# A change to a kernel

A Trainium2 kernel in Tile. Each change is traced through the code before it is run; then its result is given, and at the end why.

## The inputs

From the reference program:

~~~python
kernel_name = 'mk_adaln_attn_ffn_d1_seqx_r4_c226a1'
~~~

The reference program's inputs, by name, type and shape:

~~~text
x: float32 [8, 512, 256]
cond_1024: float32 [8, 256]
L0_cond_gate_w: float32 [768, 4]
L0_cond_gate_b: float32 [4]
L0_cond_time_w: float32 [256, 8]
L0_cond_time_b: float32 [8]
L0_cond_ew1: float32 [4, 256, 1024]
L0_cond_eb1: float32 [4, 1024]
L0_cond_ew2: float32 [4, 1024, 256]
L0_cond_eb2: float32 [4, 256]
L0_cond_sw1: float32 [256, 1024]
L0_cond_sb1: float32 [1024]
L0_cond_sw2: float32 [1024, 256]
L0_cond_sb2: float32 [256]
L0_attn_Wq: float32 [256, 512]
L0_attn_Wk: float32 [256, 512]
L0_attn_Wv: float32 [256, 512]
L0_attn_betas: float32 [1, 8, 1, 64]
L0_attn_Wo: float32 [512, 256]
L0_cond2_w_q: float32 [256, 256]
L0_cond2_b_q: float32 [256]
L0_cond2_w_k: float32 [256, 256]
L0_cond2_b_k: float32 [256]
L0_cond2_w_v: float32 [256, 256]
L0_cond2_b_v: float32 [256]
L0_cond2_w_o: float32 [256, 256]
L0_cond2_b_o: float32 [256]
L0_cond2_w_f1: float32 [256, 1024]
L0_cond2_b_f1: float32 [1024]
L0_cond2_w_f2: float32 [1024, 256]
L0_cond2_b_f2: float32 [256]
L0_cond2_w_ada: float32 [256, 1536]
L0_cond2_b_ada: float32 [1536]
L0_ffn_wqkv: float32 [2, 256, 1536]
L0_ffn_q_scale: float32 [2, 64]
L0_ffn_k_scale: float32 [2, 64]
L0_ffn_wo: float32 [2, 512, 256]
L0_ffn_ln_g: float32 [2, 256]
L0_ffn_ln_b: float32 [2, 256]
L0_ffn_w1: float32 [2, 256, 1364]
L0_ffn_b1: float32 [2, 1364]
L0_ffn_w2: float32 [2, 682, 256]
L0_ffn_b2: float32 [2, 256]
~~~

## The kernel

This version passes the check below. Parts that the changes do not touch are left out, as marked.

~~~python
import itertools
import math
from contextlib import ExitStack
import numpy as np
import concourse.bass as bass
import concourse.tile as tile
from concourse import mybir
from concourse.masks import make_identity
from concourse._compat import with_exitstack
F32 = mybir.dt.float32
AF = mybir.ActivationFunctionType
ALU = mybir.AluOpType
AX = mybir.AxisListType
PSUM = bass.MemoryType.PSUM
P = 128
NB, SEQ, DIM = 8, 512, 256
NT = SEQ // P
NE, HID = 4, 1024
TOPK = 2
NFC = HID // P
HEAD, WRIST = SEQ // 3, 2 * (SEQ // 3)
AH, ADK, NSEG = 8, 64, 8
CH, CHD = 16, 16
LH, LDK = 8, 64
GHID = int(DIM * 4 * 2 / 3)
NGC = -(-GHID // P)
TAIL = GHID - (NGC - 1) * P
GATE_AT = 64
W1_COLS = 2 * (NGC - 1) * P + GATE_AT + TAIL
NEG = -1e30
# ... lines 31 to 38 stand in the diff
END_AT = 3
TILES_AHEAD = 3
# ... lines 41 to 50 left out
E_ROW = 4 * HID + NFC
# ... lines 52 to 54 left out
N_COLS = C_LAYER + 2 * LAYER_COLS
class Core:
# ... lines 57 to 63 stand in the diff
        n = in_.shape[0]
        self.nc.tensor.transpose(out, in_, self.ident[:n, :n])
HOLD, URGENT, BULK = "hold", "urgent", "bulk"
def persistent(k, pool):
    nc = k.nc
    k.X = pool.tile([P, NB * NT, DIM], F32, name="X")
# ... lines 70 to 75 stand in the diff
    k.cols = pool.tile([P, N_COLS], F32, name="cols")
class Beats:
    def __init__(self):
        self.live, self.now = [], 0
    def start(self, f, first=None):
        self.live.append([f, first])
    def advance(self, *others):
        live = [s for b in (self, *others) for s in b.live]
        for s in sorted(live, key=lambda s: (URGENT, None, BULK).index(s[1])):
            s[1] = next(s[0], HOLD)
        for b in (self, *others):
            b.live[:] = [s for s in b.live if s[1] is not HOLD]
            b.now += 1
    def until(self, *rest):
        while self.now % 8 in rest:
            yield
def load_first(k, A, wS):
    nc = k.nc
    x = lambda b, lo, hi: (
        k.X[:, b * NT + lo : b * NT + hi, :],
        A["x"][b].rearrange("(t p) d -> p t d", p=P)[:, lo:hi, :],
    )
    w = lambda i: (wS[:, i * HID : (i + 1) * HID], A["w_s"][:, i * HID : (i + 1) * HID])
    for i, eng in enumerate((nc.sync, nc.scalar)):
        for o, a in (
            x(0, 2 * i, 2 * i + 2), w(i), w(2 + i), *(x(b, 0, NT) for b in range(1 + i, NB, 2))
        ):
            eng.dma_start(out=o, in_=a)
def mixture(k, A, pw, wS):
    nc, tc = k.nc, k.tc
    beats = Beats()
    segs = ((0, HEAD), (HEAD, WRIST), (WRIST, SEQ))
    with tc.tile_pool(name="a", bufs=2, side="right") as p, tc.tile_pool(
        name="aps", bufs=1, space=PSUM
    ) as ps:
        def bank(name):
            return ps.tile([P, SEQ], F32, tag="bank", name=name, bufs=4)
# ... lines 113 to 289 left out
        py, todo = {}, []
        def second(b, j, fc, hT):
            w2 = (wS if j < 0 else wR[b, j])[:, 2 * HID : 4 * HID]
            w2 = w2.rearrange("p (f d) -> p f d", f=NFC)
            last = j == TOPK - 1 and fc == NFC - 1
            for oc in range(2):
                k.mm(py[b][oc], w2[:, fc, oc * P : (oc + 1) * P], hT, j < 0 and fc == 0, last)
            if last:
                for oc in range(2):
                    for i, (lo, hi) in enumerate(segs):
                        nc.vector.tensor_scalar(
                            k.ccT[:, b, oc, lo:hi],
                            py[b][oc][:, lo:hi],
                            bias[:, oc, b, i : i + 1],
                            None,
                            ALU.add,
                        )
        def first(b, j, fc):
            w = wS if j < 0 else wR[b, j]
            w1 = w[:, : 2 * HID].rearrange("p (c f) -> p c f", c=2)
            ph = bank("ph")
            hT = p.tile([P, SEQ], F32, tag="hT", name="hT", bufs=4)
            for kc in range(2):
                k.mm(ph, w1[:, kc, fc * P : (fc + 1) * P], k.ccT[:, b, kc, :], kc == 0, kc == 1)
            nc.scalar.activation(
                hT, ph, AF.Gelu_apprx_tanh, bias=w[:, 4 * HID + fc : 4 * HID + fc + 1]
            )
            if j >= 0:
                nc.vector.tensor_mul(hT, hT, wm[b][:, j, :])
            todo.append((b, j, fc, hT))
# ... lines 320 to 323 left out
        for _ in transposed(0):
            pass
        beats.start(gating())
        for n, (b, j) in enumerate(order):
            if j < 0:
                py[b] = [ps.tile([P, SEQ], F32, tag="py", name="py", bufs=4) for _ in range(2)]
            for fc in range(NFC):
# ... lines 331 to 343 left out
                first(b, j, fc)
                beats.advance()
                if len(todo) > 2:
                    second(*todo.pop(0))
# ... lines 348 to 363 stand in the diff
            out=gate[:, 0, :], in_=A["betas"].to_broadcast([P, AH * ADK])
        )
        nc.scalar.activation(gate[:, 0, :], gate[:, 0, :], AF.Sigmoid)
        nc.vector.tensor_scalar(gate[:, 1, :], gate[:, 0, :], -1.0, 1.0, ALU.mult, ALU.add)
# ... lines 368 to 378 left out
        qT, kT, sqT = (p.tile([P, np_, SEQ], F32, name=n) for n in ("qT", "kT", "sqT"))
        sk = p.tile([P, NT, AH * ADK], F32, name="sk")
        def project(b):
            xT = k.ccT[:, b]
            n = 2 * np_
            pps, es, sks, tps = {}, {}, {}, {}
            for j in range(n + 5):
                i = j - 1
                if 0 <= i < n:
                    dst = (qT if i >= np_ else kT)[:, i % np_, :]
                    nc.scalar.copy(dst, pps.pop(i))
                i = j - 5
                if 0 <= i < np_:
                    nc.scalar.copy(
                        sk[:, :, i * P : (i + 1) * P],
                        tps.pop(i).rearrange("p (t f) -> p t f", t=NT),
# ... lines 395 to 401 stand in the diff
                if 0 <= i < n:
                    e = es.pop(i)
                    if i >= np_:
                        dst = sqT[:, i % np_, :]
                    else:
                        dst = sks[i] = e
# ... lines 408 to 411 left out
                if 0 <= i < np_:
                    tp = tps[i] = bank("skt")
                    skT = sks.pop(i)
                    for t in range(NT):
                        k.tr(tp[:, t * P : (t + 1) * P], skT[:, t * P : (t + 1) * P])
                if j < n:
                    w = wq if j >= np_ else wk
                    f = slice(j % np_ * P, (j % np_ + 1) * P)
# ... lines 420 to 428 stand in the diff
            for kc in range(2):
                k.mm(pp, xT[:, kc, t * P : (t + 1) * P], wv[:, kc, :], kc == 0, kc == 1)
            yield URGENT
            v = p.tile([P, AH * ADK], F32, tag="v", name="v", bufs=2)
            nc.scalar.copy(v, pp)
            yield BULK
            v2 = v.rearrange("p (a h d) -> p a h d", a=np_, h=2)
# ... lines 436 to 445 left out
        def increments(j):
# ... lines 447 to 460 left out
            def add():
                for s in segs:
                    for a2 in range(2):
                        pairs = slice(2 * a2, 2 * a2 + 2)
                        for rows, o, i in ((slice(0, 64), 0, 0), (slice(64, P), 65, 64)):
                            nc.vector.tensor_add(
                                st[rows, s + 1, pairs, o : o + 65],
                                st[rows, s, pairs, o : o + 65],
                                incs[a2][s % 2][rows, :, i : i + 65],
# ... lines 470 to 477 stand in the diff
                if add:
                    add()
                sc = [bank("sc")[:, : np_ * 64].rearrange("p (a j) -> p a j", a=np_) for _ in range(2)]
                for pair in range(np_):
                    for half in range(2):
                        s = slice(t * P + 64 * half, t * P + 64 * half + 64)
                        for h in range(2):
                            r = slice(64 * h, 64 * h + 64)
                            k.mm(
                                sc[h][64 * half : 64 * half + 64, pair, :],
                                qT[r, pair, s],
# ... lines 489 to 496 stand in the diff
                        sb[:, h], sc[h], mx[:, h].unsqueeze(2).to_broadcast([P, np_, 64])
                    )
                nd = [bank("nd").rearrange("p (a f) -> p a f", a=2) for _ in range(2)]
                for pair in range(np_):
# ... lines 501 to 524 left out
        def attend(b, t, sb, att):
# ... lines 526 to 533 left out
            tps = [bank("prT").rearrange("p (h j) -> p h j", h=4) for _ in range(2)]
# ... lines 535 to 540 left out
            dot = [
                bank("dot")[:, : 4 * 65].rearrange("p (h j) -> p h j", h=4) for _ in range(2)
            ]
            for h in range(AH):
# ... lines 545 to 551 stand in the diff
                nc.vector.tensor_mul(
                    d[:, hs], dot[i][:, :, :64], rl[:, hs].unsqueeze(2).to_broadcast([P, 4, 64])
# ... lines 554 to 559 left out
            tp = bank("attT")
# ... lines 561 to 567 stand in the diff
            for c in range(4):
                k.mm(o, attT[:, c, :], wo[:, c, :], c == 0, c == 3)
            yield URGENT
# ... lines 571 to 588 stand in the diff
        )
# ... lines 590 to 598 stand in the diff
    for i in range(3):
# ... lines 600 to 605 left out
    for _ in rsqrt_steps(nc, x, y, t):
# ... lines 607 to 615 left out
class Norms:
# ... lines 617 to 623 stand in the diff
        c, r = self.new(w, f"{tag}c"), self.new(w, f"{tag}r")
        nc.vector.tensor_scalar_max(c, n2, EPS * EPS)
        if w <= NT:
            nc.gpsimd.tensor_tensor(r, c, self.k.mhalf.to_broadcast([P, w]), ALU.pow)
# ... lines 628 to 636 left out
    def shorten(self, n2, by=1.0, tag="sh"):
        _, r = yield from self.inverse(n2, tag)
# ... lines 639 to 663 left out
def modulated(nm, xs, sh, sc, v, junk):
    nc = nm.k.nc
    bn, mv = nm.new(NT * 6, "bn"), nm.new(NT * 2, "mv")
    bn = bn.rearrange("p (t c) -> p t c", t=NT)
    mv = mv.rearrange("p (t c) -> p t c", t=NT)
    for t in range(NT):
        nc.vector.bn_stats(bn[:, t, :], xs[t])
        nc.vector.bn_aggr(mv[:, t, :], bn[:, t, :])
        if t == 1:
            yield
    mean, var = mv[:, :, 0], mv[:, :, 1]
    x2 = nm.pool.tile([P, NT], F32, tag=f"{nm.name}_x2", name="x2", bufs=4)
    stt = nc.vector.scalar_tensor_tensor
    stt(x2, mean, float(DIM), mean, ALU.mult, ALU.mult)
    stt(x2, var, float(DIM), x2, ALU.mult, ALU.add)
    g = None
    for i, g in enumerate(returned(nm.log(x2))):
        if i == 2:
            for t in range(2):
                stt(v[:, t, :], xs[t], mean[:, t : t + 1], sc, ALU.subtract, ALU.mult)
        if g is None:
            yield
    a = nm.new(NT, "ln_a")
    r = nm.new(NT, "ln_r")
    nc.vector.tensor_mul(a, g, g)
    nc.vector.tensor_mul(a, a, var)
    nc.vector.tensor_scalar_add(a, a, 1e-6)
    nc.gpsimd.tensor_tensor(r, a, nm.k.mhalf.to_broadcast([P, NT]), ALU.pow)
    yield
    for t in range(2, NT):
        stt(v[:, t, :], xs[t], mean[:, t : t + 1], sc, ALU.subtract, ALU.mult)
    yield
    nc.vector.tensor_mul(r, r, g)
# ... lines 697 to 713 stand in the diff
        for t in range(NT):
            k.tr(tps[kc][:, t * P : (t + 1) * P], v[:, t, kc * P : (kc + 1) * P])
    yield URGENT
# ... lines 717 to 736 stand in the diff
                u[:, t, lo:hi], pp, f[:, t : t + 1], b_qkv[:, lo:hi], ALU.mult, ALU.add
            )
        if i < len(halves):
# ... lines 740 to 746 stand in the diff
    cf = yield from nm.shorten(u2, BETA_RATIO)
    c2 = nm.new(NT * 3, "c2")
    nc.vector.tensor_mul(c2, cf, cf)
    h3 = h2.rearrange("p (s h) -> p s h", h=CH)
    wide = lambda a: a.unsqueeze(2).to_broadcast([P, NT * 3, CH])
    nc.vector.tensor_mul(h3, h3, wide(c2))
    yield
    fh = yield from nm.shorten(h2)
# ... lines 755 to 824 stand in the diff
                tp = bank("flip")
                for t in range(NT):
                    k.tr(tp[:, t * P : (t + 1) * P], src[:, t, kc * P : (kc + 1) * P])
                yield URGENT
                nc.vector.tensor_copy(out[:, kc, :], tp)
        def sums(xs, u, gate, acc, evict, ready):
            u2, a2, xa = acc
            made, left = {}, [NT]
            def rest():
# ... lines 834 to 855 left out
        def joined(nm, xs, x2, u, acc):
# ... lines 857 to 881 left out
            for t in range(NT + 1):
# ... lines 883 to 887 left out
                if t < NT:
                    nc.scalar.activation(xs[t], xs[t], AF.Copy, scale=e[:, t : t + 1])
# ... lines 890 to 933 stand in the diff
                    )
                if jt == NT - 1:
                    start(finish(g, oT))
# ... lines 937 to 982 left out
        def middle(b):
# ... lines 984 to 987 left out
            for t in range(NT + 1):
# ... lines 989 to 994 left out
                if t < NT:
                    sq = p.tile([P, D], F32, tag="sqm", name="sqm")
# ... lines 997 to 1006 left out
            for i in range(2):
                ts = slice(2 * i, 2 * i + 2)
                o3 = o[:, ts, :].rearrange("p t (h d) -> p (t h) d", d=CHD)
                w2c = w[:, 2 * i * CH : 2 * (i + 1) * CH]
# ... lines 1011 to 1017 stand in the diff
            def project():
                for t in range(NT):
                    pps[t] = bank("wo")[:, :D]
# ... lines 1021 to 1026 left out
            next(pr)
            yield
# ... lines 1029 to 1034 stand in the diff
            nm, xs = norms[f"e{b % 2}"], tiles(b)
# ... lines 1036 to 1043 stand in the diff
                nc.scalar.activation(v[:, t, :], v[:, t, :], AF.Copy, scale=f[:, t : t + 1])
            yield
            vT = p.tile([P, 2, SEQ], F32, tag="vT", name="vT")
            yield from flip(v, vT)
            uT = p.tile([P, NFC, SEQ], F32, tag="uT", name="uT")
            sq = p.tile([P, SEQ], F32, tag="sqs", name="sqs")
            pps, sqs, f2, made, summed = {}, {}, {}, [], []
            acc = [nm.new(NT, f"j_{i}") for i in ("u2", "a2", "xa")]
            def f1():
                for fc in range(NFC + 1):
# ... lines 1054 to 1058 left out
                    if fc < NFC:
                        pp = pps[fc] = bank("f1")
# ... lines 1061 to 1106 left out
            for _ in sums(xs, v, gate, acc, evict, lambda t: t in f2):
                next(pr, None)
# ... lines 1109 to 1132 stand in the diff
        until_heads.close()
        layers.open_attention()
        i, even = PROJECT_AT - 8 * TILES_AHEAD, True
        while beats.live or waiting:
            if waiting:
                start(end(waiting.pop(0)))
# ... lines 1139 to 1145 left out
        until_end.close()
        layers.open_rest()
        while layers.beat(i):
# ... lines 1149 to 1183 stand in the diff
    def load_w1(l):
        m = 4 * D + 2 * W1_COLS
        w1 = W["w1", l] = p2.tile([P, 2, W1_COLS], F32, tag="w1", name="w1")
# ... lines 1187 to 1189 left out
    def load_w2(l):
# ... lines 1191 to 1193 left out
            out=w2, in_=A["w_d"][l][:, m:].rearrange("p (c f) -> p c f", c=NGC)
        )
# ... lines 1196 to 1214 stand in the diff
        load_w1(0)
        load_w2(0)
        C["g"] = p2.tile([P, NGC, SEQ], F32, name="g")
# ... lines 1218 to 1221 left out
    def project(m):
        n, t = divmod(m, NT)
        l, b = divmod(n, NB)
        wqkv, rot = W["qkv", l], W["rot", l]
        hT, kT = C["hT"], C["kT"]
        tp = bank("hTp")[:, : 2 * P].rearrange("p (c n) -> p c n", c=2)
        for kc in range(2):
# ... lines 1229 to 1232 left out
        def project_to(i):
            o = bank("qkv"[i])
            for kc in range(2):
                k.mm(
                    o,
                    hT[:, kc, 1 - kc + t * P : 1 - kc + (t + 1) * P],
                    wqkv[:, kc, i * I : (i + 1) * I],
                    kc == 0,
                    kc == 1,
# ... lines 1242 to 1254 stand in the diff
            yield URGENT
            cs = slice(i * I, (i + 1) * I)
            nc.scalar.copy(qk[:, cs], o)
# ... lines 1258 to 1269 left out
        nc.scalar.copy(v, o)
        nc.scalar.activation(sq[:, I:], qk[:, I:], AF.Square)
        nc.gpsimd.tensor_mul(y2[:, :, :, half:], x[:, :, :, :half], tab(1, half, LDK))
# ... lines 1273 to 1279 stand in the diff
            pass
        yield
        nc.vector.tensor_add(t1, t1, t2)
        k1 = t1[:, I:].rearrange("p (h d) -> p h d", h=LH)
        nc.vector.tensor_mul(
            k1, k1, rn[:, LH:].unsqueeze(2).to_broadcast([P, LH, LDK])
# ... lines 1286 to 1292 stand in the diff
                k.tr(tps[i][:, c, :], t1[:, i * I + c * P : i * I + (c + 1) * P])
        yield URGENT
        nc.scalar.copy(qT, tps[0])
        nc.vector.tensor_copy(kT[:, :, t * P : (t + 1) * P], tps[1])
    def attend(m):
        n, t = divmod(m, NT)
        l, b = divmod(n, NB)
        qT, kT, rn, wo = S.pop(("qT", m)), C["kT"], S.pop(("rn", m)), W["wo", l]
# ... lines 1301 to 1304 left out
        win = C["win"][:, (2 - nw) * P :]
# ... lines 1306 to 1367 left out
        for half in range(2):
# ... lines 1369 to 1375 left out
            for i in range(nw):
                dst = prT[:, 4 * (half * nw + i) : 4 * (half * nw + i + 1)]
# ... lines 1378 to 1383 left out
        for pair in range(np_):
            for w in range(nw):
                for i in range(2):
                    h = 2 * pair + i
                    k.mm(
                        po[64 * i : 64 * i + 64, pair, :],
                        S["v", m + 1 - nw + w][:, h * LDK : (h + 1) * LDK],
                        prT[:, h * nw + w, :],
                        w == 0,
# ... lines 1393 to 1399 stand in the diff
        for c in range(4):
            k.mm(pp, oT[:, c, :], wo[:, c, :], c == 0, c == 3)
        yield URGENT
        y = k.X[:, b * NT : (b + 1) * NT, :]
        nc.vector.tensor_add(y[:, t, :], y[:, t, :], pp)
        if t == 0:
# ... lines 1406 to 1408 left out
            S["bn", n] = sm.tile([P, NT, 2, 6], F32, tag="bn", name="bn")
            S["mv", n] = sm.tile([P, NT, 2], F32, tag="mv", name="mv")
# ... lines 1411 to 1416 left out
        for _ in range(SHIFT_BEATS):
# ... lines 1418 to 1422 left out
    def ffn(n):
# ... lines 1424 to 1451 left out
        for kc in range(2):
# ... lines 1453 to 1491 left out
        pp = hidden("agt", 2 * (NGC - 1) * P, gr.stop)
# ... lines 1493 to 1499 left out
        for t in range(NT):
# ... lines 1501 to 1513 left out
            if l == 1:
# ... lines 1515 to 1517 left out
                eng = nc.sync if t % 2 else nc.scalar
# ... lines 1519 to 1521 left out
    def beat(i):
        m, r = divmod(i, 8)
        if r == 0 and 0 <= m < nt:
            beats.start(attend(m), BULK)
# ... lines 1526 to 1532 stand in the diff
    k = Core(tc)
    dram = ctx.enter_context(tc.tile_pool(name="dram", bufs=1, space=bass.MemoryType.DRAM))
    k.ada = dram.tile([NB, 6 * DIM], F32, name="ada")
    k.x1 = dram.tile([NB, SEQ, DIM], F32, name="x1d")
    persistent(k, ctx.enter_context(tc.tile_pool(name="keep", bufs=1)))
    ctx.enter_context(tc.manual_schedule())
# ... lines 1539 to 1560 stand in the diff
    out = np.zeros((c * P, n), w.dtype)
    out[:r] = w
# ... lines 1563 to 1565 left out
def _shape_constants():
    f32 = np.float32
    c = {}
    tok = np.arange(SEQ)
# ... lines 1570 to 1581 left out
    rot = np.stack(
        [
            np.stack([8.0 * dup(np.cos(fr) * sc), dup(np.cos(fr) / sc)], 1),
            np.stack([8.0 * neg(np.sin(fr) * sc), neg(np.sin(fr) / sc)], 1),
        ],
        1,
# ... lines 1588 to 1609 left out
    qkv = lambda s: [f("cond2", f"{s}_{n}") for n in "qkv"]
# ... lines 1611 to 1649 left out
def kernel(**inputs):
# ... lines 1651 to 1653 left out
    arrays, A = {}, {}
    for n, a in _pack({n: np.asarray(v) for n, v in inputs.items()}).items():
        arrays[f"in_{n}_dram"] = a
        A[n] = nc.dram_tensor(
# ... lines 1658 to 1664 left out
~~~

## The check

Each version is built for the chip and then run in the instruction-level simulator with its race detector on. The run must end, and the outputs must be finite and agree with the reference within bounds. A version can fail by a data race, a semaphore race, a deadlock, NaN or inf, wrong values, a read of memory that it has not written, or a refusal by the build. The simulator fills memory that was never written with NaN and refuses most reads of bytes that still belong to an earlier tile. Tile gives a tile its slot at its first write; tiles of one tag take their slots in the order in which the code first writes them, while other ready work may be reordered; a deadlock over slots is found when the kernel is built.

## Change 1, to the kernel above

~~~diff
--- before.py
+++ after.py
@@ -31,8 +31,8 @@
 LEAST = -3e38
 GATE_BEATS = 3
 ADAPTIVE_AT = 6
-BEGIN_IN = NB - 2
-E_BUFS = 3
+BEGIN_IN = NB - 3, 1
+SECOND_AFTER = 26
 READ_AT = 10
 BEGIN_AHEAD = 43
 HEADS_AHEAD = 9
@@ -57,7 +57,8 @@
     def __init__(self, tc):
         self.tc, self.nc = tc, tc.nc
     def area(self, i, n=1):
-        return self.ccT.rearrange("p b c f -> p (b c f)")[:, i * 1024 : (i + n) * 1024]
+        a, b = int(i * 1024), int((i + n) * 1024)
+        return self.ccT.rearrange("p b c f -> p (b c f)")[:, a:b]
     def mm(self, out, lhsT, rhs, start=True, stop=True):
         self.nc.tensor.matmul(out, lhsT=lhsT, rhs=rhs, start=start, stop=stop)
     def tr(self, out, in_):
@@ -70,6 +71,8 @@
     k.ident = pool.tile([P, P], F32, name="ident")
     k.ones = pool.tile([NB, P], F32, name="ones")
     k.mhalf = pool.tile([P, 1], F32, name="mhalf")
+    k.least = pool.tile([P, 1], F32, name="least")
+    nc.gpsimd.memset(k.least, 1e-24)
     make_identity(nc, k.ident)
     nc.vector.memset(k.ones, 1.0)
     nc.vector.memset(k.mhalf, -0.5)
@@ -348,16 +351,106 @@
             phase += j >= 0
         for t in todo:
             second(*t)
-def memory_attention(k, A, wB, bank, norm_b):
+class Banks:
+    def __init__(self, pool):
+        self.pool, self.n, self.all = pool, 0, True
+    def __call__(self, name):
+        self.n += 1
+        if self.all and self.n % 8 == 0:
+            return self.acc(name)
+        return self.pool.tile([P, SEQ], F32, tag="bank", name=name, bufs=7)
+    def acc(self, name):
+        return self.pool.tile([P, SEQ], F32, tag="acc", name=name)
+class Block:
+    def __init__(self, k, A, pool, wB, bank):
+        self.k, self.A, self.wB, self.bank, self.beats = k, A, wB, bank, Beats()
+        self.norms = Norms(k, pool, "b")
+        self.S, self.Q, self.begun = {}, {}, []
+        self.tok = {}
+        self.aug = [pool.tile([P, NT, 4, 32], F32, name="v_aug0", bufs=1)]
+        self.qkT = [[pool.tile([P, SEQ], F32, name=f"qkT0{i}", bufs=1) for i in range(2)]]
+        self.wqkv = wB[:, : 6 * DIM].rearrange("p (c f) -> p c f", c=2)
+        self.b_qkv = wB[:, 6 * DIM : 9 * DIM]
+        self.sq = wB[:, 9 * DIM : 12 * DIM]
+        self.rows = [wB[:, i * DIM : (i + 1) * DIM] for i in (12, 13)]
+        self.junk = [wB[:, i * DIM : (i + 1) * DIM] for i in (14, 15)]
+        self.new_aug(self.aug[0])
+    def new_aug(self, t):
+        self.k.nc.gpsimd.memset(t, 0.0)
+        self.k.nc.gpsimd.memset(t[:, :, :, CHD : CHD + 1], 1.0)
+    def load(self):
+        nc, A = self.k.nc, self.A
+        nc.sync.dma_start(out=self.wB[:, : 6 * DIM], in_=A["w_c"][:, : 6 * DIM])
+        nc.gpsimd.dma_start(
+            out=self.b_qkv, in_=A["rows_c"][:, : 3 * DIM].to_broadcast([P, 3 * DIM])
+        )
+    def begins(self, b):
+        k = self.k
+        rows = self.rows
+        if b == 1:
+            rows = [k.area(6.75, 0.25), k.area(5.75, 0.25)]
+        for i in range(2):
+            ada_row(k, b, i, rows[i])
+        self.S[b] = yield from begin(
+            k, self.norms, self.bank, b, rows, lambda kc: self.wqkv[:, kc, :], self.b_qkv, self.sq
+        )
+        self.begun.append(b)
+    def first(self, b_qkv):
+        k = self.k
+        w = [k.area(3, 0.75), k.area(5, 0.75)]
+        rows = [k.area(3.75, 0.25), k.area(5.75, 0.25)]
+        for i in range(2):
+            k.nc.sync.dma_start(
+                out=w[i], in_=self.A["w_c"][:, 3 * i * DIM : 3 * (i + 1) * DIM]
+            )
+            ada_row(k, 0, i, rows[i])
+        self.S[0] = yield from begin(
+            k, self.norms, self.bank, 0, rows, lambda kc: w[kc], b_qkv, k.area(6, 0.75)
+        )
+        self.begun.append(0)
+        self.tok[0] = k.area(3).rearrange("p (i t h d) -> p i t h d", i=2, t=NT, h=4)
+        k.nc.gpsimd.memset(self.tok[0], 0.0)
+        yield from self.heads(0)
+    def heads(self, g):
+        k, nc = self.k, self.k.nc
+        b, a = divmod(g, CH // 4)
+        u = self.S[b]["u"].rearrange("p t (i h d) -> p i t h d", i=3, d=CHD)
+        fac = self.S[b]["fh"].rearrange("p (t i h) -> p i t h", t=NT, i=3)
+        hs = slice(4 * a, 4 * a + 4)
+        tok, aug = self.tok[1 + g % 2 if g else 0], self.aug[g % 4]
+        yield BULK
+        for i, eng in enumerate((nc.vector, nc.gpsimd, nc.gpsimd)):
+            dst = aug if i == 2 else tok[:, i]
+            eng.tensor_mul(
+                dst[:, :, :, :CHD],
+                u[:, i, :, hs, :],
+                fac[:, i, :, hs].unsqueeze(3).to_broadcast([P, NT, 4, CHD]),
+            )
+        yield
+        yield
+        T = self.Q[g] = self.qkT[g % 2]
+        tps = []
+        for i in range(3):
+            if i:
+                nc.scalar.copy(T[i - 1], tps.pop(0))
+            if i < 2:
+                tps.append(self.bank("qkT"))
+                for t in range(NT):
+                    k.tr(
+                        tps[-1][:, t * P : (t + 1) * P],
+                        tok[:, i, t, :, :].rearrange("p h d -> p (h d)"),
+                    )
+            yield URGENT
+def memory_attention(k, A, wB, block):
     nc, tc = k.nc, k.tc
     wq, wk, wv = (
         wB[:, i * 1024 : (i + 1) * 1024].rearrange("p (c f) -> p c f", c=2) for i in range(3)
     )
     wo = wB[:, 3072:].rearrange("p (c f) -> p c f", c=4)
     np_ = AH // 2
-    beats = Beats()
+    beats, bank = block.beats, block.bank
     start = beats.start
-    first = {}
+    attended = []
     with tc.tile_pool(name="b", bufs=1) as p:
         gate = p.tile([P, 2, AH * ADK], F32, name="gate")
         nc.gpsimd.dma_start(
@@ -395,7 +488,7 @@
                     )
                 i = j - 2
                 if 0 <= i < n:
-                    e = es[i] = p.tile([P, SEQ], F32, tag="e", name="e", bufs=E_BUFS)
+                    e = es[i] = p.tile([P, SEQ], F32, tag="e", name="e", bufs=2)
                     nc.scalar.activation(e, (qT if i >= np_ else kT)[:, i % np_, :], AF.Relu, scale=-1.0)
                     nc.scalar.activation(e, e, AF.Exp, scale=-1.0)
                 i = j - 3
@@ -420,9 +513,15 @@
                     pp = pps[j] = bank("proj")
                     for kc in range(2):
                         k.mm(pp, w[:, kc, f], xT[:, kc, :], kc == 0, kc == 1)
+                if b == NB - 1 and j == n:
+                    block.load()
                 if j == READ_AT:
                     start(read(b))
                 yield URGENT
+        def second():
+            for _ in range(SECOND_AFTER):
+                yield
+            yield from block.begins(1)
         def values(b, t):
             xT = k.ccT[:, b]
             pp = bank("projv")
@@ -470,8 +569,6 @@
                             )
             return add
         def read(b):
-            if b == BEGIN_IN:
-                start(begin_first())
             add = increments(0)
             yield URGENT
             for t in range(NT):
@@ -489,8 +586,11 @@
                                 kT[r, pair, s],
                             )
                 yield URGENT
+                if (b, t) == BEGIN_IN:
+                    start(block.first(b_qkv))
+                    start(second())
                 mx = p.tile([P, 2, np_], F32, tag="mx", name="mx", bufs=2)
-                sb = p.tile([P, 2, np_, 64], F32, tag="sb", name="sb", bufs=3)
+                sb = p.tile([P, 2, np_, 64], F32, tag="sb", name="sb", bufs=2)
                 for h in range(2):
                     nc.vector.tensor_reduce(mx[:, h], sc[h], AX.X, ALU.max)
                     nc.vector.tensor_sub(
@@ -545,7 +645,7 @@
                 k.mm(dot[h // 4][:, h % 4, :], prT[:, h, :], v1[b % 2][:, t, h, :])
             yield URGENT
             rl = p.tile([P, AH], F32, tag="rl", name="rl", bufs=2)
-            d = p.tile([P, AH, 64], F32, tag="d", name="d", bufs=2)
+            d = p.tile([P, AH, 64], F32, tag="d", name="d")
             for i in range(2):
                 hs = slice(4 * i, 4 * i + 4)
                 nc.vector.reciprocal(rl[:, hs], dot[i][:, :, 64])
@@ -561,7 +661,7 @@
             for c in range(4):
                 k.tr(tp[:, c * P : (c + 1) * P], att[:, c * P : (c + 1) * P])
             yield URGENT
-            attT = p.tile([P, 4, P], F32, tag="attTs", name="attTs", bufs=2)
+            attT = p.tile([P, 4, P], F32, tag="attTs", name="attTs")
             nc.scalar.copy(attT, tp.rearrange("p (c t) -> p c t", c=4))
             yield
             o = bank("o")[:, :DIM]
@@ -571,18 +671,7 @@
             x = k.X[:, b * NT + t, :]
             nc.vector.tensor_add(x, x, o)
             nc.sync.dma_start(out=k.x1[b, t * P : (t + 1) * P, :], in_=x)
-        def begin_first():
-            wqkv, rest = k.area(3, 2)[:, : 6 * DIM], k.area(4)[:, 2 * DIM :]
-            nc.sync.dma_start(out=wqkv, in_=A["w_c"][:, : 6 * DIM])
-            rows = ada_rows(k, 0, 0, 2, rest.rearrange("p (n d) -> p n d", n=2))
-            first.update(
-                (
-                    yield from begin(
-                        k, norm_b, bank, 0, rows, wqkv.rearrange("p (c f) -> p c f", c=2),
-                        b_qkv, lambda: k.area(5)[:, : 3 * DIM],
-                    )
-                )
-            )
+            attended.append((b, t))
         b_qkv = p.tile([P, 3 * DIM], F32, name="b_qkv0")
         nc.gpsimd.dma_start(
             out=b_qkv, in_=A["rows_c"][:, : 3 * DIM].to_broadcast([P, 3 * DIM])
@@ -590,9 +679,8 @@
         for t in range(NT):
             start(values(0, t))
         start(project(0))
-        while beats.live:
+        while len(attended) < NB * NT or not block.begun:
             beats.advance()
-    return first
 def rsqrt_steps(nc, x, y, t):
     bits = lambda a: a.bitcast(mybir.dt.int32)
     nc.vector.tensor_scalar(bits(y), bits(x), -0.5, float(0x5F3759DF), ALU.mult, ALU.add)
@@ -617,7 +705,7 @@
     def __init__(self, k, pool, name):
         self.k, self.pool, self.name = k, pool, name
     def new(self, n, tag):
-        bufs = 1 if n > 3 * NT and tag != "h2" else 2
+        bufs = 1 if n > 3 * NT and (self.name, tag) not in (("b", "h2"), ("b", "shr")) else 2
         return self.pool.tile([P, n], F32, tag=f"{self.name}_{tag}{n}", name=tag, bufs=bufs)
     def inverse(self, n2, tag):
         nc, w = self.k.nc, n2.shape[1]
@@ -697,17 +785,17 @@
     v2 = nm.new(NT, "v2")
     for t in range(NT + 1):
         if t:
-            nc.scalar.activation(junk(), v[:, t - 1, :], AF.Square, accum_out=v2[:, t - 1 : t])
+            nc.scalar.activation(junk, v[:, t - 1, :], AF.Square, accum_out=v2[:, t - 1 : t])
         if t < NT:
             stt(v[:, t, :], v[:, t, :], r[:, t : t + 1], sh, ALU.mult, ALU.add)
         yield
     return v2, x2
-def begin(k, nm, bank, b, rows, wqkv, b_qkv, square):
+def begin(k, nm, bank, b, rows, wqkv, b_qkv, sq):
     nc, D = k.nc, DIM
-    u = k.area(3 * (b % 2), 3).rearrange("p (t f) -> p t f", t=NT)
-    v, vT = k.area(6).rearrange("p (t d) -> p t d", t=NT), k.area(6).rearrange("p (c n) -> p c n", c=2)
+    u = k.area(5 * (b % 2), 3).rearrange("p (t f) -> p t f", t=NT)
+    v, vT = k.area(4).rearrange("p (t d) -> p t d", t=NT), k.area(4).rearrange("p (c n) -> p c n", c=2)
     xs = [k.X[:, b * NT + t, :] for t in range(NT)]
-    v2, x2 = yield from modulated(nm, xs, rows[:, 0, :], rows[:, 1, :], v, lambda: u[:, 0, :D])
+    v2, x2 = yield from modulated(nm, xs, rows[0], rows[1], v, u[:, NT - 1, :D])
     f = yield from nm.shorten(v2)
     tps = [bank("flip") for _ in range(2)]
     for kc in range(2):
@@ -717,20 +805,18 @@
     for kc in range(2):
         nc.vector.tensor_copy(vT[:, kc, :], tps[kc])
     h2 = nm.new(NT * 48, "h2")
-    sq = {}
     halves = [(t, lo, hi) for t in range(NT) for lo, hi in ((0, 512), (512, 768))]
     for i in range(len(halves) + 4):
         if i >= 4 and i % 2 == 0:
             t = i // 2 - 2
             nc.vector.reduce_sum(
                 h2[:, t * 48 : (t + 1) * 48],
-                sq.pop(t).rearrange("p (h d) -> p h d", d=CHD),
+                sq.rearrange("p (h d) -> p h d", d=CHD),
                 AX.X,
             )
         if i >= 3 and i % 2 and i // 2 - 1 < NT:
             t = i // 2 - 1
-            sq[t] = square()
-            nc.scalar.activation(sq[t], u[:, t, :], AF.Square)
+            nc.scalar.activation(sq, u[:, t, :], AF.Square)
         if 1 <= i <= len(halves):
             t, lo, hi = halves[i - 1]
             nc.vector.scalar_tensor_tensor(
@@ -740,7 +826,7 @@
             t, lo, hi = halves[i]
             pp = bank("qkv")[:, : hi - lo]
             for kc in range(2):
-                k.mm(pp, vT[:, kc, t * P : (t + 1) * P], wqkv[:, kc, lo:hi], kc == 0, kc == 1)
+                k.mm(pp, vT[:, kc, t * P : (t + 1) * P], wqkv(kc)[:, lo:hi], kc == 0, kc == 1)
         yield URGENT
     u2 = nm.new(NT * 3, "u2")
     nc.vector.reduce_sum(u2, h2.rearrange("p (s h) -> p s h", h=CH), AX.X)
@@ -755,70 +841,58 @@
     fh3 = fh.rearrange("p (s h) -> p s h", h=CH)
     nc.vector.tensor_mul(fh3, fh3, wide(cf))
     return dict(u=u, fh=fh, x2=x2)
-def ada_rows(k, b, lo, n, out):
+def ada_row(k, b, i, out):
     k.nc.sync.dma_start(
-        out=out.rearrange("p n d -> p (n d)"),
-        in_=k.ada[b : b + 1, lo * DIM : (lo + n) * DIM].to_broadcast([P, n * DIM]),
+        out=out, in_=k.ada[b : b + 1, i * DIM : (i + 1) * DIM].to_broadcast([P, DIM])
     )
-    return out
-def last_stages(k, A, out, bank, acc, norm_b, first):
+def last_stages(k, A, out, block):
     nc, tc = k.nc, k.tc
     D = DIM
     nq = CH // 4
+    bank, acc = block.bank, block.bank.acc
+    bank.all = False
+    S, Q, begun = block.S, block.Q, block.begun
     with ExitStack() as stack:
-        until_end, until_heads, until_begun = ExitStack(), ExitStack(), ExitStack()
+        until_end, until_heads = ExitStack(), ExitStack()
         right = lambda s, name, bufs=1: s.enter_context(
             tc.tile_pool(name=name, bufs=bufs, side="right")
         )
         p, sm = right(until_end, "ce"), right(until_end, "csm", 2)
-        pa, pb = right(until_heads, "ca"), right(until_begun, "cb")
-        def begin_rows(b):
-            return ada_rows(k, b, 0, 2, pb.tile([P, 2, D], F32, tag="ada_a", name="ada_a"))
-        rows_1 = begin_rows(1)
-        b_qkv = pb.tile([P, 3 * D], F32, name="b_qkv")
+        pa = right(until_heads, "ca")
         rows = p.tile([P, 2 * D], F32, name="rows_c")
-        nc.gpsimd.dma_start(out=b_qkv, in_=A["rows_c"][:, : 3 * D].to_broadcast([P, 3 * D]))
         nc.gpsimd.dma_start(out=rows, in_=A["rows_c"][:, 3 * D :].to_broadcast([P, 2 * D]))
         b_o, b_f2 = rows[:, :D], rows[:, D:]
-        wqkv = pb.tile([P, 6 * D], F32, name="wqkv_c")
         wC = p.tile([P, 18 * D], F32, name="wC")
-        nc.sync.dma_start(out=wqkv, in_=A["w_c"][:, : 6 * D])
         for i, (lo, hi) in enumerate(((0, 2), (2, 10), (10, 18))):
             eng = nc.sync if i % 2 else nc.scalar
             eng.dma_start(
                 out=wC[:, lo * D : hi * D], in_=A["w_c"][:, (6 + lo) * D : (6 + hi) * D]
             )
-        wqkv = wqkv.rearrange("p (c f) -> p c f", c=2)
         wo = wC[:, : 2 * D].rearrange("p (c f) -> p c f", c=2)
         w1 = wC[:, 2 * D : 10 * D].rearrange("p (c f) -> p c f", c=2)
         w2 = wC[:, 10 * D :].rearrange("p (c f) -> p c f", c=NFC)
-        qk_tok = [pa.tile([P, 2, NT, 4, 32], F32, name=f"qk_tok{i}") for i in range(2)]
-        v_aug = [pa.tile([P, NT, 4, 32], F32, name=f"v_aug{i}") for i in range(4)]
-        for i, t in enumerate(v_aug):
-            nc.gpsimd.memset(t, 0.0)
-            nc.gpsimd.memset(t[:, :, :, CHD : CHD + 1], 1.0)
-            if i < 2:
-                nc.vector.memset(qk_tok[i], 0.0)
+        for i in range(1, 4):
+            block.aug.append(pa.tile([P, NT, 4, 32], F32, name=f"v_aug{i}"))
+            block.new_aug(block.aug[i])
+        for i in (2, 1):
+            block.tok[i] = pa.tile([P, 2, NT, 4, 32], F32, name=f"qk_tok{i}")
+            nc.vector.memset(block.tok[i], 0.0)
+        block.qkT.append([pa.tile([P, SEQ], F32, name=f"qkT1{i}") for i in range(2)])
         ones = p.tile([P, 1], F32, name="ones_col")
         nc.gpsimd.memset(ones, 1.0)
-        S, Q = {0: first}, {}
         norms = {n: Norms(k, sm, n) for n in ("m", "e0", "e1")}
-        def begins(b):
-            rows = rows_1 if b == 1 else begin_rows(b)
-            S[b] = yield from begin(
-                k, norm_b, bank, b, rows, wqkv, b_qkv,
-                lambda: pb.tile([P, 3 * D], F32, tag="sq", name="sq"),
-            )
-            begun.append(b)
         def adaptive(b, lo, n, tag):
-            return ada_rows(k, b, lo, n, p.tile([P, n, D], F32, tag=tag, name=tag))
+            out = p.tile([P, n, D], F32, tag=tag, name=tag)
+            nc.sync.dma_start(
+                out=out.rearrange("p n d -> p (n d)"),
+                in_=k.ada[b : b + 1, lo * D : (lo + n) * D].to_broadcast([P, n * D]),
+            )
+            return out
         def square_sum(src, out):
-            junk = p.tile([P, D], F32, tag="junk", name="junk")
-            nc.scalar.activation(junk, src, AF.Square, accum_out=out)
+            nc.scalar.activation(block.junk[0], src, AF.Square, accum_out=out)
         def dot(a, b, out):
-            junk = p.tile([P, D], F32, tag="junkv", name="junkv")
             nc.vector.scalar_tensor_tensor(
-                junk, a, 1.0, b, ALU.mult, ALU.mult, accum_out=out
+                block.junk[1], a, 1.0, b, ALU.mult, ALU.mult, accum_out=out
             )
         def flip(src, out):
             for kc in range(2):
@@ -890,44 +964,13 @@
                 yield
         def tiles(b):
             return [k.X[:, b * NT + t, :] for t in range(NT)]
-        def heads(g):
-            b, a = divmod(g, nq)
-            u = S[b]["u"].rearrange("p t (i h d) -> p i t h d", i=3, d=CHD)
-            fac = S[b]["fh"].rearrange("p (t i h) -> p i t h", t=NT, i=3)
-            hs = slice(4 * a, 4 * a + 4)
-            tok, aug = qk_tok[g % 2], v_aug[g % 4]
-            yield BULK
-            for i, eng in enumerate((nc.vector, nc.gpsimd, nc.gpsimd)):
-                dst = aug if i == 2 else tok[:, i]
-                eng.tensor_mul(
-                    dst[:, :, :, :CHD],
-                    u[:, i, :, hs, :],
-                    fac[:, i, :, hs].unsqueeze(3).to_broadcast([P, NT, 4, CHD]),
-                )
-            yield
-            yield
-            Q[g] = []
-            tps = []
-            for i in range(3):
-                if i:
-                    dst = pa.tile([P, SEQ], F32, tag="qk"[i - 1] + "T", name="qkT", bufs=2)
-                    nc.scalar.copy(dst, tps.pop(0))
-                    Q[g].append(dst)
-                if i < 2:
-                    tps.append(bank("qkT"))
-                    for t in range(NT):
-                        k.tr(
-                            tps[-1][:, t * P : (t + 1) * P],
-                            tok[:, i, t, :, :].rearrange("p h d -> p (h d)"),
-                        )
-                yield URGENT
         def attention():
             pend = []
             def values(g, jt, pts, oT):
                 for h in range(4):
                     k.mm(
                         oT[32 * h : 32 * h + 32, :],
-                        v_aug[g % 4][:, jt, h, :],
+                        block.aug[g % 4][:, jt, h, :],
                         pts[h // 2][:, h % 2, :],
                         jt == 0,
                         jt == NT - 1,
@@ -1011,7 +1054,7 @@
                 eng = nc.gpsimd if i else nc.vector
                 eng.tensor_mul(o3, o3, w2c.unsqueeze(2).to_broadcast([P, 2 * CH, CHD]))
             yield
-            oT = k.area(7).rearrange("p (c n) -> p c n", c=2)
+            oT = k.area(3).rearrange("p (c n) -> p c n", c=2)
             yield from flip(o, oT)
             acc = [nm.new(NT, f"j_{i}") for i in ("u2", "a2", "xa")]
             pps = {}
@@ -1029,6 +1072,8 @@
             for _ in sums(xs, o, gate, acc, evict, lambda t: t in pps):
                 next(pr, None)
                 yield
+            if b == NB - 1:
+                layers.open_wo()
             yield from joined(nm, xs, x2, o, acc)
             waiting.append(b)
         def end(b):
@@ -1036,8 +1081,7 @@
             rows = adaptive(b, 3, 2, "ada_e")
             v = p.tile([P, NT, D], F32, tag="v_e", name="v", bufs=2)
             v2, x2 = yield from modulated(
-                nm, xs, rows[:, 0, :], rows[:, 1, :], v,
-                lambda: p.tile([P, D], F32, tag="junk", name="junk"),
+                nm, xs, rows[:, 0, :], rows[:, 1, :], v, block.junk[0]
             )
             f = yield from nm.shorten(v2)
             for t in range(NT):
@@ -1109,24 +1153,23 @@
                 yield
             yield from joined(nm, xs, x2, v, acc)
         n = 8 * nq
-        beats, waiting, begun, middles = Beats(), [], [0], []
+        beats, waiting, middles = block.beats, [], []
         start = beats.start
-        layers = Windowed(k, A, out, stack, bank, acc)
+        layers = Windowed(k, A, out, stack, block)
         steps = attention()
-        for i in range(-HEADS_AHEAD, NB * n + 2):
+        for i in range(8 - HEADS_AHEAD, NB * n + 2):
             if i >= 0:
                 next(steps, None)
             b, r = divmod(i + BEGIN_AHEAD, n)
-            if r == 0 and b < NB or i == -HEADS_AHEAD:
-                start(begins(b))
+            if r == 0 and b < NB:
+                start(block.begins(b))
             if (i + HEADS_AHEAD) % 8 == 0 and 0 <= i + HEADS_AHEAD < NB * n:
-                start(heads((i + HEADS_AHEAD) // 8))
+                start(block.heads((i + HEADS_AHEAD) // 8))
             if waiting and (i % n == END_AT or i > (NB - 1) * n):
                 start(end(waiting.pop(0)))
             beats.advance()
             if len(begun) == NB:
                 begun.clear()
-                until_begun.close()
                 layers.open_weights()
         while len(middles) < NB:
             beats.advance()
@@ -1149,35 +1192,44 @@
             layers.beats.advance()
             i += 1
 class Windowed:
-    def __init__(self, k, A, out, stack, bank, acc):
+    def __init__(self, k, A, out, stack, block):
         self.beats, self.beat = Beats(), None
-        self.open_weights, self.open_attention, self.open_rest, self.beat = _windowed(
-            k, A, out, stack, self.beats, bank, acc
+        self.open_weights, self.open_attention, self.open_wo, self.open_rest, self.beat = _windowed(
+            k, A, out, stack, self.beats, block
         )
-def _windowed(k, A, out, stack, beats, bank, acc):
+def _windowed(k, A, out, stack, beats, block):
     nc, tc = k.nc, k.tc
     np_ = LH // 2
     I, D = LH * LDK, DIM
     nt = 2 * NB * NT
     W, S, C = {}, {}, {}
+    wB, bank, acc = block.wB, block.bank, block.bank.acc
     turn = itertools.cycle(range(3))
     def pool(name, bufs=1):
         return stack.enter_context(tc.tile_pool(name=name, bufs=bufs))
     def load_attention(l, p):
-        wqkv = W["qkv", l] = p.tile([P, 2, 3 * I], F32, name=f"wqkv{l}")
+        if l:
+            wqkv = p.tile([P, 2, 3 * I], F32, name=f"wqkv{l}")
+        else:
+            wqkv = wB[:, : 6 * I].rearrange("p (c f) -> p c f", c=2)
+        W["qkv", l] = wqkv
         nc.sync.dma_start(out=wqkv, in_=A["w_qkv"][l].rearrange("p (c f) -> p c f", c=2))
         if l:
             rot = p.tile([P, NT, 4 * LDK], F32, name=f"rot{l}")
         else:
-            rot = k.area(6).rearrange("p (t f) -> p t f", t=NT)
+            rot = k.area(4).rearrange("p (t f) -> p t f", t=NT)
         nc.gpsimd.dma_start(out=rot, in_=A["cst_rot"].rearrange("p t a b d -> p t (a b d)"))
-        scl = p.tile([P, 4 * LDK], F32, tag=f"scl{l}", name="scl")
+        scl = wB[:, 12 * DIM : 13 * DIM]
         nc.gpsimd.dma_start(out=scl, in_=A["qk_scale"][l].to_broadcast([P, 4 * LDK]))
         for t in range(NT):
             nc.gpsimd.tensor_mul(rot[:, t, :], rot[:, t, :], scl)
         W["rot", l] = rot.rearrange("p t (a b d) -> p t a b d", a=2, b=2)
     def load_wo(l, p):
-        wo = W["wo", l] = p.tile([P, 4, D], F32, name=f"wo{l}")
+        if l:
+            wo = p.tile([P, 4, D], F32, name=f"wo{l}")
+        else:
+            wo = k.area(3).rearrange("p (c f) -> p c f", c=4)
+        W["wo", l] = wo
         nc.sync.dma_start(
             out=wo, in_=A["w_d"][l][:, : 4 * D].rearrange("p (c f) -> p c f", c=4)
         )
@@ -1196,19 +1248,20 @@
         b2 = W["b2", l] = p2.tile([P, D], F32, tag="b2", name="b2")
         nc.gpsimd.dma_start(out=b2, in_=A["rows_d"][l].to_broadcast([P, D]))
     def open_weights():
-        p = pool("dw")
-        load_attention(0, p)
-        win = C["win"] = p.tile([P, 2 * P], F32, name="win")
+        load_attention(0, None)
+        win = C["win"] = wB[:, 13 * DIM : 14 * DIM]
         nc.gpsimd.dma_start(out=win, in_=A["cst_win"])
-        least = C["least"] = p.tile([P, 1], F32, name="least")
-        nc.gpsimd.memset(least, 1e-24)
     def open_attention():
         nonlocal p, sm
         p, sm = pool("d1"), pool("dsm", 2)
-        load_wo(0, p)
         C["kT"] = k.area(0, 2).rearrange("p (c n) -> p c n", c=np_)
         C["hT"] = p.tile([P, 2, SEQ + 2], F32, name="hT")
         nc.gpsimd.memset(C["hT"][:, 1, 0:1], 0.0)
+        C["qT"] = [
+            block.aug[0].rearrange("p t h d -> p t (h d)"),
+            block.qkT[0][1].rearrange("p (c t) -> p c t", c=np_),
+            p.tile([P, np_, P], F32, name="qT"),
+        ]
     def open_rest():
         nonlocal p2
         p2 = pool("d2")
@@ -1242,13 +1295,13 @@
                 )
             return o
         def tmp(name):
-            return k.area(2 + next(turn))
+            return k.area(5 + (m + next(turn)) % 3)
         heads = lambda a: a.rearrange("p (s h d) -> p s h d", s=2, h=LH)
         half = LDK // 2
         tab = lambda i, lo, hi: (
             rot[:, t, i, :, lo:hi].unsqueeze(2).to_broadcast([P, 2, LH, hi - lo])
         )
-        qk = k.area(5)
+        qk = k.area(2)
         t1, t2, sq = tmp("t1"), tmp("t2"), tmp("sq")
         for i in range(2):
             o = project_to(i)
@@ -1273,7 +1326,7 @@
         yield
         ss = sm.tile([P, 2 * LH], F32, tag="ss", name="ss")
         nc.vector.reduce_sum(ss, sq.rearrange("p (h d) -> p h d", d=LDK), AX.X)
-        nc.vector.tensor_tensor(ss, ss, C["least"].to_broadcast([P, 2 * LH]), ALU.max)
+        nc.vector.tensor_tensor(ss, ss, k.least.to_broadcast([P, 2 * LH]), ALU.max)
         rn = S["rn", m] = sm.tile([P, 2 * LH], F32, tag="rn", name="rn", bufs=4)
         yield
         for _ in rsqrt_steps(nc, ss, rn, sm.tile([P, 2 * LH], F32, tag="rt", name="rt")):
@@ -1286,7 +1339,7 @@
         )
         yield
         yield
-        qT = S["qT", m] = p.tile([P, np_, P], F32, tag="qT", name="qT", bufs=3)
+        qT = S["qT", m] = C["qT"][m % 3]
         tps = [bank("qkTp").rearrange("p (c t) -> p c t", c=np_) for _ in range(2)]
         for i in range(2):
             for c in range(np_):
@@ -1393,7 +1446,7 @@
                         w == nw - 1,
                     )
         yield URGENT
-        oT = p.tile([P, np_, P], F32, tag="oT", name="oT")
+        oT = block.qkT[0][0].rearrange("p (c t) -> p c t", c=np_)
         nc.vector.tensor_copy(oT, po)
         yield
         pp = bank("wo")[:, :D]
@@ -1526,7 +1579,7 @@
         if r == PROJECT_AT and m + TILES_AHEAD < nt:
             beats.start(project(m + TILES_AHEAD))
         return i < 8 * nt or beats.live
-    return open_weights, open_attention, open_rest, beat
+    return open_weights, open_attention, lambda: load_wo(0, p), open_rest, beat
 @with_exitstack
 def stack_kernel(ctx: ExitStack, tc: tile.TileContext, A, out: bass.AP):
     nc = tc.nc
@@ -1539,22 +1592,17 @@
     k.ccT = ctx.enter_context(tc.tile_pool(name="cc", bufs=1)).tile(
         [P, NB, 2, SEQ], F32, name="ccT"
     )
-    norm_b = Norms(k, ctx.enter_context(tc.tile_pool(name="nb", bufs=2)), "b")
-    with tc.tile_pool(name="wb", bufs=1) as pb:
-        wB = pb.tile([P, 4096], F32, name="wB")
-        with tc.tile_pool(name="wa", bufs=1, side="right") as pa:
-            wS = pa.tile([P, E_ROW], F32, name="wS")
-            load_first(k, A, wS)
-            nc.sync.dma_start(out=wB, in_=A["w_b"])
-            mixture(k, A, pa, wS)
-        ps = ctx.enter_context(tc.tile_pool(name="ps", bufs=1, space=PSUM))
-        def bank(name):
-            return ps.tile([P, SEQ], F32, tag="bank", name=name, bufs=7)
-        def acc(name):
-            return ps.tile([P, SEQ], F32, tag="acc", name=name)
-        turn = itertools.cycle([bank] * 7 + [acc])
-        first = memory_attention(k, A, wB, lambda name: next(turn)(name), norm_b)
-    last_stages(k, A, out, bank, acc, norm_b, first)
+    pool = ctx.enter_context(tc.tile_pool(name="nb", bufs=2))
+    wB = pool.tile([P, 4096], F32, name="wB", bufs=1)
+    with tc.tile_pool(name="wa", bufs=1, side="right") as pa:
+        wS = pa.tile([P, E_ROW], F32, name="wS")
+        load_first(k, A, wS)
+        nc.sync.dma_start(out=wB, in_=A["w_b"])
+        mixture(k, A, pa, wS)
+    bank = Banks(ctx.enter_context(tc.tile_pool(name="ps", bufs=1, space=PSUM)))
+    block = Block(k, A, pool, wB, bank)
+    memory_attention(k, A, wB, block)
+    last_stages(k, A, out, block)
 def _rows(w):
     r, n = w.shape
     c = -(-r // P)
~~~

### Trace

1. Hunks in order.
- Constants: `BEGIN_IN = NB - 3, 1` is the tuple (5, 1). `SECOND_AFTER = 26` is new and `E_BUFS` goes.
- `area` takes fractions of 1024 columns of `ccT` (8192 columns; area b is batch b's `ccT`).
- `k.least` is added, a [128, 1] tile.
- `Banks` and `Block` are new. They carry the bank rotation, norms, `aug`, `qkT`, views of `wB`, and `heads`/`begins`/`first`.
- `memory_attention`: `block.load`, `second`, an earlier start of `first`, and fewer buffers for `e`, `sb`, `d`, `attTs`. The loop now ends on `attended` and `begun`.
- `Norms.new`: buffer counts change. `begin`: new areas, `sq` passed in.
- `last_stages`: tiles replaced by `block` views, loop starts at `8 - HEADS_AHEAD`, `oT` to area 3, `open_wo` added.
- `_windowed`: `wqkv0`, `scl`, `win` in `wB`; `wo0` now in an area, `rot0`, `qk`, `tmp` moved among areas; two of the three `qT` slots and `oT` in old block tiles.
- `stack_kernel`: `wB` in the lasting pool `nb`.

2. Fractional areas. `area(3, 0.75)` is 3072:3840, 768 columns, one kc row of `w_c` (3·DIM = 768). `area(3.75, 0.25)` is 3840:4096, 256 columns. `area(6.75, 0.25)` is 6912:7168. All products are exact, so `int` loses nothing. `wqkv(kc)[:, lo:hi]` with halves (0,512),(512,768) stays inside 768.

3. Does `first` overwrite a live `ccT` batch? It begins in `read(5)` at t = 1. It writes areas 3 and 5 by DMA, area 4 as `v`, areas 0 to 2 as `u`, area 6 as `sq`. `project(5)` issues its last matmul at j = 7, and `read(5)` starts at j = `READ_AT` = 10, so its projection reads of area 5 are behind. Areas 0 to 4 belong to earlier batches. Area 6 is still batch 6's input at that moment. `sq` is first written in `begin` at i = 3 of the halves, after all of `modulated` and one `shorten`. The line that starts `project(6)` and `values(6, t)` is left out, so the distance cannot be counted in full.

4. Does `second` come late enough? It yields 26 times, then writes rows into areas 6.75 and 5.75. Area 5.75 held `first`'s scale row, read only in `modulated`. The last-stage constants bound a whole `begin`: `BEGIN_AHEAD` 43 less `HEADS_AHEAD` 9 leaves 34 beats up to the heads. The matmuls are followed there by four drain trips, two shortens and several yields, so `first`'s `vT` in area 4 is read out well before beat 34. The second `v` in area 4 comes some beats after beat 26. Both are in program order if the bounds hold, and Tile then adds the waits.

5. Are the weights of `begins(1)` loaded first? It uses `wB[:, :1536]`, `b_qkv` 1536:2304, `sq` 2304:3072. `block.load()` runs in `project(7)` at j = n = 8, after the wk matmuls (j 0 to 3) and wq matmuls (j 4 to 7). So 0:2048 is no longer needed. Columns 2048:2304 are part of wv, which `values(7, t)` reads. The start of `values(7)` is not printed. For batch 0 all four are started before the project, and each issues its matmuls on its first beat. Nothing printed puts `values(7)` after j = 8. Whether beat 26 plus `modulated` lies behind the load depends on the same omitted starts; the visible lines do not contradict it.

6. wo is `wB[:, 3072:]`. `rows` (3072:3584) and `junk` (3584:4096) overlap it. `begins(1)` avoids them through `if b == 1`, and `first` passes its own rows. `junk` and `rows` are used only in `last_stages`, entered once `attended` has 32 entries. Each entry is appended after that token block's matmul with `wo`. This closes.

7. `begins(1)` puts `u` in `area(5, 3)`, areas 5 to 7. The row t = 0 is 5.0 to 5.75, over `first`'s w[1]; t = 1 and 2 cover the two row buffers, read earlier in `modulated`. The junk `u[:, 3, :256]` is 7.25 to 7.5, batch 7's input, hence again after `project(7)` if step 5 holds. For even b, `u` is areas 0 to 2; `v` is 4, and 3 is `tok[0]` and then `oT`. No two overlap.

8. Heads. `first` itself runs `heads(0)` with `tok[0]`, zeroed by the memset: 2·4·4·32 = 1024 columns. `1 + g % 2 if g else 0` parses as (1 + g%2) if g, else 0. g = 1 takes `tok[2]`, g = 2 takes `tok[1]`, both zeroed. The loop begins at i = -1, where (i + 9) % 8 = 0 starts `heads(1)`; g = 31 starts at i = 239. `begins(2)` starts at i = 21 (21 + 43 = 64), and `heads(3)` started at i = 15. `u` of batch 0 is read by then. b = 1 would have been i = -11, so it is not begun twice. `aug[1..3]` and `qkT[1]` are appended before the first beat there.

9. Could closing pool `b` cut off a live read? `b_qkv` lives in it and `first`'s `begin` reads it. The loop runs until `block.begun` holds 0, appended after `begin` returned. `heads(0)` and `begins(1)` use `ccT` and pools that outlast `b`, nothing from `b` itself. This is closed by `or not block.begun`.

10. PSUM. `Banks` gives seven `bank` tiles and then `acc`, as before, until `bank.all = False`. A begin tile in `acc` at the handover is read at the next URGENT step, before attention's first step at i = 0. Matmul outputs stay at 512 fp32 or less, within one bank as the PSUM page of the Trainium skill requires. The extra begin adds one or two tiles a beat, read in the next beat.

11. Buffers and norms. `h2` and `shr` of "b" get two buffers, enough for two live batches of `fh`. `e` falls to two: written at j = i + 2, used from j = i + 3. `sb`, `d` and `attTs` are merely less overlapped, unless a slot is wanted before its last reader is traced; the attend lines are partly omitted. Space: `nb` gains `wB` (16 KiB) and 6.75 KiB, while later pools lose comparable tiles. The total cannot be formed.

12. Windowed layers. `open_weights` runs once `begun` has eight entries, so `wB[:, :3072]`, the row slots and area 4 are free. `scl` takes row slot 12 and `win` slot 13; `junk` 14 and 15 stay apart for `end`. Area map: `kT` 0 and 1, `qk` 2, `wo` 3, `rot` 4, `tmp` 5 to 7. `open_wo` runs in `middle(7)` after `sums` needed every `pps[t]`, thus after all reads of `oT` in area 3.

13. `tmp` rotates by m. At m = 0, t1, t2, sq are areas 5, 6, 7; at m = 1 they are 6, 7, 5. So the next t1 falls on the old t2, and the next sq falls on the old t1, later than the old scheme reused t1. `turn` advances three per project and realigns. `qT` slots: `aug[0]` and `qkT[0][1]` are 512 columns each, idle after the heads close, plus one new tile. `qkT[0][0]` holds `oT`.

14. New operands: `k.least` is written in `persistent` before any read, and the gpsimd operands are all in SBUF.

15. Weighing: no printed line yields a certain fault. The riskiest access is `begins(1)` over `wB` and areas 5 to 7, resting on the 26-beat count; the load placed at `j == n` is the line that closes the wB side as far as shown. The next risk is wrong values from that timing, then a slot deadlock. The forecast is a pass.

Verdict before the run: it passes the check (chance of passing: 73 in 100).

### Result

The version passed the check. It also gave the right result on a Trainium2 chip.

## Why change 1 passed

A near version deadlocked:

~~~text
DeadlockException: Deadlock detected!
Tile shr_6637 (needed by I-6640, InstTensorScalarPtr from kernel.py::686) is waiting for a slot of tag 'b_shr192' of pool 'nb' (bufs=1); all of that tag's slots are held by shr_6098.
If the tiles on a line above must be live at the same time, raise bufs= for their tag or give some of them another tag.
  line 1703, in kernel: with tile.TileContext(nc) as tc:
~~~

From that version to this one (the hunks that bear on the fault; 11 others are left out):

~~~diff
--- before.py
+++ after.py
@@ -706,5 +706,5 @@
         self.k, self.pool, self.name = k, pool, name
     def new(self, n, tag):
-        bufs = 1 if n > 3 * NT and tag != "h2" else 2
+        bufs = 1 if n > 3 * NT and (self.name, tag) not in (("b", "h2"), ("b", "shr")) else 2
         return self.pool.tile([P, n], F32, tag=f"{self.name}_{tag}{n}", name=tag, bufs=bufs)
     def inverse(self, n2, tag):
~~~

`Norms.new` builds the tag from name, tag and width, so `b_shr192` can only come from `fh = yield from nm.shorten(h2)`, with `h2` of width `NT * 48` = 192.

After this change `begins(1)` is started inside `memory_attention`, while `heads(1)` to `heads(3)`, which still read batch 0's `fh`, are started only in the `last_stages` loop. Batch 1's `fh` is therefore first written before batch 0's last reads are issued, and two must be live.

The line that keeps this right is `(self.name, tag) not in (("b", "h2"), ("b", "shr"))`, which gives that tag two slots. The near version had `tag != "h2"`, so one slot: the message shows one `shr` waiting for the slot held by `shr_6098`. That these are batches 1 and 0 is likely, since the message names no batch.

The earlier kernel also had one slot. There `begins(1)` started at i = -9 and `heads(3)` at i = 15, 24 beats later, with `fh` made late in `begin`; issue order likely protected it.

Two slots suffice later: `begins(2)` starts at i = 21, after `heads(3)`. The rule is Tile's slot rule, stated by the message: tiles live together need separate slots.

The trace in hindsight. The forecast was right. Step 11 decided it: "`h2` and `shr` of "b" get two buffers, enough for two live batches of `fh`". It did not say why two are live, namely that `heads(1)` to `heads(3)` are issued only in `last_stages`; step 15 ranked the `wB` timing above slots.

Steps 3 and 5 rested on starts that were left out, and step 4 on a bound in beats taken from the constants; step 11 also rested on omitted attend lines and an unformed space total. The pass settles the build, space and slot doubts, and the race detector found no unordered access; the chip gave the right result as well.

To carry over. When a producer is moved earlier, past the point where its previous result's last readers are issued, count the live tiles of each of its tags, helper results included, against that tag's `bufs`.
